# A change to a kernel

A Trainium2 kernel in Tile. Each change is traced through the code before it is run; then its result is given, and at the end why.

## The kernel

This version passes the check below.

~~~python
import math
import numpy as np
import concourse.bass as bass
import concourse.tile as tile
from concourse import bass_isa, mybir
from concourse._compat import with_exitstack
from concourse.masks import make_identity
F32 = mybir.dt.float32
I32 = mybir.dt.int32
U32 = mybir.dt.uint32
AF = mybir.ActivationFunctionType
ALU = mybir.AluOpType
AX = mybir.AxisListType
PSUM = bass.MemoryType.PSUM
DRAM = bass.MemoryType.DRAM
P = 128
LN_EPS = 1e-5
RMS_EPS = 1e-6
HEADS = 16
ROPE_BASE = 10000.0
CAP = 0.125
def _drain(gen):
    for _ in gen:
        pass
@with_exitstack
def scan_layer(ctx, tc, x, x1_dram, a_log, dskip, xpT, dtT, dtb, ident):
    nc = tc.nc
    B, L, D = x.shape
    N = a_log.shape[1]
    R, E = dtT.shape[0], xpT.shape[1]
    ND = D // P
    NT = L // P
    LH = 512
    NH = L // LH
    TH = LH // P
    S = 32
    NS = P // S
    G = 2
    AHEAD_V, AHEAD_A, AHEAD_T, BEHIND = 8, 5, 2, 6
    TD = TH // 2
    assert ND == NS
    const = ctx.enter_context(tc.tile_pool(name="s_const", bufs=1))
    pool = ctx.enter_context(tc.tile_pool(name="s_pool", bufs=2))
    small = ctx.enter_context(tc.tile_pool(name="s_small", bufs=2))
    dram = ctx.enter_context(tc.tile_pool(name="s_dram", bufs=2, space=DRAM))
    psy = ctx.enter_context(tc.tile_pool(name="s_psy", bufs=1, space=PSUM))
    psm = ctx.enter_context(tc.tile_pool(name="s_psm", bufs=4, space=PSUM))
    xp_sb = const.tile([P, ND, E], F32, tag="xp_sb", name="xp_sb")
    nc.sync.dma_start(xp_sb, xpT.rearrange("(c p) e -> p c e", p=P))
    dt_sb = const.tile([E + 1, D], F32, tag="dt_sb", name="dt_sb")
    nc.vector.memset(dt_sb, 0.0)
    nc.scalar.dma_start(dt_sb[:R, :], dtT)
    nc.scalar.dma_start(dt_sb[E : E + 1, :], dtb.rearrange("(o d) -> o d", o=1))
    xps = []
    for i in range(2):
        t = const.tile([E + 1, LH], F32, tag=f"xp{i}", name=f"xp{i}")
        nc.vector.memset(t[E : E + 1, :], 1.0)
        xps.append(t)
    a_sb = const.tile([P, ND, N], F32, tag="a_sb", name="a_sb")
    nc.sync.dma_start(a_sb, a_log.rearrange("(c p) n -> p c n", p=P))
    nc.scalar.activation(a_sb, a_sb, AF.Exp)
    nc.vector.tensor_scalar(a_sb, a_sb, -1.0, None, ALU.mult)
    d_row = const.tile([ND, P], F32, tag="d_row", name="d_row")
    nc.sync.dma_start(d_row, dskip.rearrange("(c p) -> c p", p=P))
    d_ps = psm.tile([P, 512], F32, tag="m", name="d_ps")
    nc.tensor.matmul(d_ps[:, :ND], d_row, ident[:ND, :ND], start=True, stop=True)
    d_col = const.tile([P, ND], F32, tag="d_col", name="d_col")
    nc.vector.tensor_copy(d_col, d_ps[:, :ND])
    eye = const.tile([P, S], F32, tag="eye", name="eye")
    for i in range(NS):
        r = slice(i * S, (i + 1) * S)
        nc.vector.tensor_copy(eye[r, :], ident[r, i * S : (i + 1) * S])
    skip = const.tile([P, ND, S], F32, tag="skip", name="skip")
    for dc in range(ND):
        nc.vector.tensor_scalar(skip[:, dc, :], eye, d_col[:, dc : dc + 1], None, ALU.mult)
    xt, norm, ready, carry, rows_c = {}, {}, {}, {}, {}
    def load(b):
        xt[b] = pool.tile([P, NT, D], F32, tag="xt", name=f"xt_{b}")
        for q in range(NH):
            nc.sync.dma_start(
                xt[b][:, q * TH : (q + 1) * TH, :],
                x[b, q * LH : (q + 1) * LH, :].rearrange("(c p) d -> p c d", p=P),
            )
    clock = [0]
    def until(k):
        while clock[0] < k:
            yield
    def stats(b):
        st = small.tile([P, NT, nc.vector.BN_STATS_DIM], F32, tag="st", name=f"st_{b}")
        mv = small.tile([P, NT, nc.vector.BN_AGGR_DIM], F32, tag="mv", name=f"mv_{b}")
        rstd = small.tile([P, NT], F32, tag="rstd", name=f"rstd_{b}")
        off = small.tile([P, NT], F32, tag="off", name=f"off_{b}")
        for c in range(NT):
            yield from until(36 + 2 * c)
            nc.vector.bn_stats(st[:, c, :], xt[b][:, c, :])
            nc.vector.bn_aggr(mv[:, c, :], st[:, c, :])
        nc.vector.tensor_scalar(rstd, mv[:, :, 1], LN_EPS, None, ALU.add)
        yield from until(56)
        nc.scalar.activation(rstd, rstd, AF.Sqrt)
        yield from until(59)
        nc.vector.reciprocal(rstd, rstd)
        nc.vector.scalar_tensor_tensor(off, mv[:, :, 0], -1.0, rstd, ALU.mult, ALU.mult)
        norm[b] = (rstd, off)
    def bank(name):
        return psm.tile([P, 512], F32, tag="m", name=name)
    def prep(b, half):
        s = f"{b}_{half}"
        rstd, off = norm[b]
        u = pool.tile([P, TH, D], F32, tag="u", bufs=1, name=f"u_{s}")
        for c in range(TH):
            yield from until(1 + c)
            q = half * TH + c
            nc.scalar.activation(
                u[:, c, :], xt[b][:, q, :], AF.Identity,
                bias=off[:, q : q + 1], scale=rstd[:, q : q + 1],
            )
        uT = pool.tile([P, ND, LH], F32, tag="uT", name=f"uT_{s}")
        for c in range(TH):
            yield from until(10 + 2 * c)
            tp = bank(f"tpu_{s}_{c}").rearrange("p (c f) -> p c f", c=ND)
            for dc in range(ND):
                nc.tensor.transpose(tp[:, dc, :], u[:, c, dc * P : (dc + 1) * P], ident)
            yield from until(11 + 2 * c)
            nc.scalar.copy(uT[:, :, c * P : (c + 1) * P], tp)
        yield from until(19)
        pp = bank(f"pp_{s}")
        for dc in range(ND):
            yield from until(19 + dc // 2)
            nc.tensor.matmul(
                pp[:E, :], xp_sb[:, dc, :], uT[:, dc, :], start=(dc == 0), stop=(dc == ND - 1)
            )
        yield from until(21)
        xp = xps[half % 2]
        nc.scalar.copy(xp[:E, :], pp[:E, :])
        yield from until(22)
        bc = dram.tile([N, LH], F32, tag="bc", name=f"bc_{s}")
        nc.sync.dma_start(bc, xp[R + N : E, :])
        rows_c[halves.index((b, half))] = bc
        tb = bank(f"tb_{s}")[:, : TH * 2 * N].rearrange("p (c e) -> p c e", c=TH)
        for c in range(TH):
            nc.tensor.transpose(
                tb[:, c, :], xp[R:E, c * P : (c + 1) * P], ident[R:E, R:E]
            )
        yield from until(23)
        bT = small.tile([P, TH, N], F32, tag="bT", name=f"bT_{s}")
        nc.scalar.copy(bT, tb[:, :, :N])
        delta = pool.tile([P, ND, LH], F32, tag="delta", name=f"delta_{s}")
        rest = pool.tile([P, ND, LH], F32, tag="rest", bufs=1, name=f"rest_{s}")
        def softplus(dc, k):
            yield from until(k)
            z = bank(f"z_{s}_{dc}")
            e, t = delta[:, dc, :], rest[:, dc, :]
            nc.tensor.matmul(z, dt_sb[:, dc * P : (dc + 1) * P], xp, start=True, stop=True)
            yield from until(k + 1)
            nc.scalar.activation(e, z, AF.Abs)
            nc.scalar.activation(e, e, AF.Exp, scale=-1.0)
            yield from until(k + 2)
            nc.vector.scalar_tensor_tensor(t, z, 0.0, e, ALU.max, ALU.add)
            yield from until(k + 3)
            w = bank(f"w_{s}_{dc}")
            nc.scalar.add(w, e, 1.0)
            yield from until(k + 4)
            nc.vector.scalar_tensor_tensor(
                t, w, 1.0, t, ALU.subtract, ALU.subtract, reverse1=True
            )
        under = [softplus(dc, 24 + 3 * dc) for dc in range(ND)]
        while under:
            for one in list(under):
                if next(one, "end") == "end":
                    under.remove(one)
            if under:
                yield
        yield from until(39)
        nc.scalar.activation(delta, delta, AF.Ln, bias=1.0)
        for dc in range(0, ND, 2):
            yield from until(41 + dc)
            nc.gpsimd.tensor_tensor(
                delta[:, dc : dc + 2, :], delta[:, dc : dc + 2, :], rest[:, dc : dc + 2, :], ALU.add
            )
        du = pool.tile([P, TH, D], F32, tag="du", name=f"du_{s}")
        for c in range(TH):
            yield from until(47 + 2 * c)
            tp = bank(f"tpd_{s}_{c}")
            for dc in range(ND):
                nc.tensor.transpose(
                    tp[:, dc * P : (dc + 1) * P], delta[:, dc, c * P : (c + 1) * P], ident
                )
            yield from until(48 + 2 * c)
            nc.vector.tensor_tensor(du[:, c, :], tp, u[:, c, :], ALU.mult)
        ready[b, half] = (uT, delta, du, bT)
    def finish(b, half, ys):
        s = f"{b}_{half}"
        xh = xt[b][:, half * TH : (half + 1) * TH, :].rearrange(
            "p c (j i r) -> p c j i r", i=NS, r=S
        )
        yield from until(BEHIND + 1)
        yT = []
        for i in range(NS):
            yT.append(pool.tile([P, LH], F32, tag="yT", bufs=4, name=f"yT_{s}_{i}"))
            nc.scalar.copy(yT[i], ys[i])
        for i in range(NS):
            yield from until(BEHIND + 3 + 2 * i)
            tp = bank(f"tpy_{s}_{i}").rearrange("p (c f) -> p c f", c=TH)
            for c in range(TH):
                nc.tensor.transpose(tp[:, c, :], yT[i][:, c * P : (c + 1) * P], ident)
            yield from until(BEHIND + 4 + 2 * i)
            xd = xh[:, :, :, i, :]
            nc.vector.tensor_tensor(
                xd, xd, tp.rearrange("p c (j r) -> p c j r", r=S), ALU.add
            )
        nc.sync.dma_start(
            x1_dram[b][:, half * TH : (half + 1) * TH, :],
            xt[b][:, half * TH : (half + 1) * TH, :],
        )
    halves = [(b, half) for b in range(B) for half in range(NH)]
    per_half = N * ND
    total = len(halves) * per_half
    live = {}
    def at(g):
        h, k = divmod(g, per_half)
        return (h, *divmod(k, ND))
    def scaled(g):
        h, n, k = at(g)
        _, _, du, bT = live[h]
        if k == 0:
            v_of[h, n] = (
                pool.tile([P, TD, P], F32, tag="dg", bufs=3, name=f"dg_{h}_{n}"),
                pool.tile([P, TD, D], F32, tag="v", bufs=3, name=f"v_{h}_{n}"),
            )
        c, j = k // 2 + TD * (k % 2), k // 2
        out, src = (v_of[h, n][1], du[:, c, :]) if k % 2 else (v_of[h, n][0], ident)
        nc.scalar.activation(out[:, j, :], src, AF.Copy, scale=bT[:, c, n : n + 1])
    def decays(g):
        h, n, dc = at(g)
        if dc == 0:
            da_of[h, n] = pool.tile([P, ND, LH], F32, tag="da", bufs=4, name=f"da_{h}_{n}")
        nc.scalar.activation(
            da_of[h, n][:, dc, :], live[h][1][:, dc, :], AF.Exp, scale=a_sb[:, dc, n : n + 1]
        )
    def turn(g):
        h, n, dc = at(g)
        db = bank(f"db_{h}_{n}_{dc}")
        dg, v = v_of[h, n]
        ch = slice(dc * P, (dc + 1) * P)
        for c in range(TH):
            out = db[:, c * P : (c + 1) * P]
            if c < TD:
                nc.tensor.matmul(out, live[h][2][:, c, ch], dg[:, c, :], start=True, stop=True)
            else:
                nc.tensor.transpose(out, v[:, c - TD, ch], ident)
        db_of[g] = db
        if dc == ND - 1:
            del v_of[h, n]
    def recur(g):
        h, n, dc = at(g)
        b, half = halves[h]
        if half == 0 and n == 0 and dc == 0:
            carry[b] = small.tile([P, ND, N], F32, tag="carry", name=f"carry_{b}")
        da = da_of[h, n]
        nc.vector.tensor_tensor_scan(
            da[:, dc, :], da[:, dc, :], db_of.pop(g),
            carry[b][:, dc, n : n + 1] if half else 0.0, ALU.mult, ALU.add,
        )
    def kept(g):
        h, n, dc = at(g)
        b, half = halves[h]
        if dc == ND - 1 and half + 1 < NH:
            nc.scalar.copy(carry[b][:, :, n], da_of[h, n][:, :, LH - 1])
    def weighed(g):
        h, n, dc = at(g)
        if dc % 2 == 0:
            return
        if n % G == 0 and dc == 1:
            ct_of[h] = ct_next.pop((h, n))
        hc = pool.tile([P, 2, LH], F32, tag="hc", bufs=6, name=f"hc_{h}_{n}_{dc}")
        nc.gpsimd.tensor_tensor(
            hc, da_of[h, n][:, dc - 1 : dc + 1, :],
            ct_of[h][:, n % G, :].unsqueeze(1).to_broadcast([P, 2, LH]), ALU.mult,
        )
        hc_of[h, n, dc - 1] = (hc, 0)
        hc_of[h, n, dc] = (hc, 1)
    def fetch(h, n):
        t = pool.tile([P, G, LH], F32, tag="ct", bufs=4, name=f"ct_{h}_{n}")
        nc.sync.dma_start(t, rows_c[h][n : n + G, :].partition_broadcast(P))
        ct_next[h, n] = t
    def tiles(ys, weights, rows, start, stop):
        for i in range(NS):
            r = slice(i * S, (i + 1) * S)
            for j in range(ND):
                nc.tensor.matmul(
                    ys[i][j * S : (j + 1) * S, :], weights(r, j), rows(r, j),
                    start=start, stop=stop, tile_position=(i * S, j * S),
                )
    def summed(g):
        h, n, dc = at(g)
        if dc < ND - 1:
            return
        if n == 0:
            ys_of[h] = [
                psy.tile([P, LH], F32, tag=f"y{i}", name=f"y{i}_{h}") for i in range(NS)
            ]
            uT = live[h][0]
            tiles(ys_of[h], lambda r, j: skip[r, j, :], lambda r, j: uT[r, j, :], True, False)
        hcs = [hc_of.pop((h, n, j)) for j in range(ND)]
        tiles(
            ys_of[h], lambda r, j: eye[r, :], lambda r, j: hcs[j][0][r, hcs[j][1], :],
            False, n == N - 1,
        )
    v_of, da_of, db_of, hc_of, ct_of, ct_next, ys_of = {}, {}, {}, {}, {}, {}, {}
    with tc.manual_schedule():
        load(0)
        clock[0] = per_half
        _drain(stats(0))
        _drain(prep(*halves[0]))
        live[0] = ready.pop(halves[0])
        for n in range(0, 2 * G, G):
            fetch(0, n)
        running = []
        for g in range(-AHEAD_V, total + per_half // 2):
            clock[0] = g % per_half if g >= 0 else 0
            if g % per_half == 0 and 0 <= g <= total:
                h = g // per_half
                if h + 1 < len(halves):
                    running.append(prep(*halves[h + 1]))
            if 0 <= g + AHEAD_V < total:
                h = (g + AHEAD_V) // per_half
                if h not in live:
                    live[h] = ready.pop(halves[h])
                scaled(g + AHEAD_V)
            if 0 <= g + AHEAD_A < total:
                decays(g + AHEAD_A)
            if 0 <= g + AHEAD_T < total:
                turn(g + AHEAD_T)
            if 0 <= g - 3 < total:
                kept(g - 3)
            if 0 <= g - BEHIND < total:
                summed(g - BEHIND)
            if 0 <= g < total:
                h, n, dc = at(g)
                recur(g)
                weighed(g)
                b, half = halves[h]
                if dc == 2 and n % G == 0:
                    k, m = divmod(h * N + n + 2 * G, N)
                    if k < len(halves):
                        fetch(k, m)
                if half == 0 and dc == 0 and b + 1 < B:
                    if n == 5:
                        load(b + 1)
                    if n == 8:
                        running.append(stats(b + 1))
            k = g - BEHIND
            if k >= 0 and k % per_half == per_half - 1 and k < total:
                h = k // per_half
                live.pop(h)
                running.append(finish(*halves[h], ys_of.pop(h)))
            for one in list(running):
                if next(one, "end") == "end":
                    running.remove(one)
        assert not running
@with_exitstack
def ffn_layer(
    ctx, tc, x1_dram, mask, pos, router_w, router_b, wq, wk, wv, wo, w1, w2, ln1, ln2, out, ident
):
    nc = tc.nc
    B, L, D = out.shape
    MB, _, MS, _ = mask.shape
    F = w1.shape[1]
    ND, NT, NF = D // P, L // P, F // P
    K = int(CAP * L)
    KC = K - 1
    H = HEADS
    HD = D // H
    HH = HD // 2
    RG = P // HD
    UP = F // 512
    PERIOD = 28
    assert K == P and RG * ND == H and UP == 4
    const = ctx.enter_context(tc.tile_pool(name="f_const", bufs=1))
    keep = ctx.enter_context(tc.tile_pool(name="f_keep", bufs=2))
    row = ctx.enter_context(tc.tile_pool(name="f_row", bufs=2))
    small = ctx.enter_context(tc.tile_pool(name="f_small", bufs=3))
    dram = ctx.enter_context(tc.tile_pool(name="f_dram", bufs=2, space=DRAM))
    psm = ctx.enter_context(tc.tile_pool(name="f_psm", bufs=4, space=PSUM))
    pst = ctx.enter_context(tc.tile_pool(name="f_pst", bufs=2, space=PSUM))
    psa = ctx.enter_context(tc.tile_pool(name="f_psa", bufs=1, space=PSUM))
    x1_rows = [x1_dram[b].rearrange("p c d -> (p c) d") for b in range(B)]
    out_rows = out.rearrange("b l d -> (b l) d")
    mask_rows = mask.rearrange("m o q (r k) -> (m o q r) k", k=L)
    rows_per_query = MS // L
    x1_of = {}
    def load(b, q, tag):
        if (tag, b, q) in x1_of or not 0 <= b < B:
            return
        x1_of[tag, b, q] = keep.tile([P, 2, D], F32, tag=tag, bufs=3, name=f"{tag}_{b}_{q}")
        nc.sync.dma_start(x1_of[tag, b, q], x1_dram[b][:, q : q + 2, :])
    for q in (0, 2, 4):
        load(0, q, "x1a")
    rw = const.tile([P, D], F32, tag="rw", name="rw")
    nc.sync.dma_start(rw, router_w.rearrange("d o -> (o d)").partition_broadcast(P))
    rb = const.tile([P, 1], F32, tag="rb", name="rb")
    nc.sync.dma_start(rb, router_b.partition_broadcast(P))
    gains = const.tile([ND, 2, P], F32, tag="gains", name="gains")
    for i, g in enumerate((ln1, ln2)):
        nc.sync.dma_start(gains[:, i, :], g.rearrange("(c p) -> c p", p=P))
    slot_no = const.tile([P, P], F32, tag="slot_no", name="slot_no")
    nc.gpsimd.iota(
        slot_no, pattern=[[1, P]], base=0, channel_multiplier=0,
        allow_small_or_imprecise_dtypes=True,
    )
    earlier = const.tile([P, P], F32, tag="earlier", name="earlier")
    nc.vector.memset(earlier, 1.0)
    nc.gpsimd.affine_select(
        out=earlier, in_=earlier, compare_op=ALU.is_gt, fill=0.0, base=0,
        pattern=[[-1, P]], channel_multiplier=1,
    )
    inv = const.tile([P, HH], F32, tag="inv", name="inv")
    freq = np.float32(1) / np.float32(ROPE_BASE) ** (
        np.arange(0, HD, 2, dtype=np.float32) / np.float32(HD)
    )
    for i in range(HH):
        nc.vector.memset(inv[:, i : i + 1], float(freq[i]))
    pos_i = const.tile([MB * NT, P], I32, tag="pos_i", name="pos_i")
    for m in range(MB):
        nc.sync.dma_start(
            pos_i[m * NT : (m + 1) * NT, :], pos[m, 0:L].rearrange("(c p) -> c p", p=P)
        )
    pos_r = const.tile([MB * NT, P], F32, tag="pos_r", name="pos_r")
    nc.vector.tensor_copy(pos_r, pos_i)
    pos_ps = pst.tile([P, 512], F32, tag="tp", name="pos_ps")
    nc.tensor.transpose(pos_ps[:, : MB * NT], pos_r, ident[: MB * NT, : MB * NT])
    pos_f = const.tile([P, MB, NT], F32, tag="pos_f", name="pos_f")
    nc.vector.tensor_copy(pos_f.rearrange("p m c -> p (m c)"), pos_ps[:, : MB * NT])
    POS, WT, TOK, ROW, RSTD, OFF, SIDE = range(7)
    sides = []
    for i in range(3):
        t = const.tile([P, NT, SIDE], F32, tag=f"side{i}", name=f"side{i}")
        nc.gpsimd.iota(
            t[:, :, TOK], pattern=[[P, NT]], base=0, channel_multiplier=1,
            allow_small_or_imprecise_dtypes=True,
        )
        nc.gpsimd.iota(
            t[:, :, ROW], pattern=[[1, NT]], base=0, channel_multiplier=NT,
            allow_small_or_imprecise_dtypes=True,
        )
        sides.append(t)
    w_pad = []
    for i in range(2):
        t = const.tile([P, P], F32, tag=f"w_pad{i}", name=f"w_pad{i}")
        nc.vector.memset(t, 0.0)
        w_pad.append(t)
    proj = {}
    for name, wt in (("wq", wq), ("wk", wk), ("wv", wv), ("wo", wo)):
        proj[name] = const.tile([P, ND, D], F32, tag=name, name=f"{name}_sb")
        nc.scalar.dma_start(proj[name], wt.rearrange("(c p) e -> p c e", p=P))
    w1_sb = const.tile([P, ND, F], F32, tag="w1", name="w1_sb")
    w2_sb = const.tile([P, NF, D], F32, tag="w2", name="w2_sb")
    for c in range(ND):
        nc.scalar.dma_start(w1_sb[:, c, :], w1[c * P : (c + 1) * P, :])
    for c in range(0, NF, ND):
        nc.scalar.dma_start(
            w2_sb[:, c : c + ND, :],
            w2[c * P : (c + ND) * P, :].rearrange("(c p) e -> p c e", p=P),
        )
    gain = const.tile([P, 2, ND], F32, tag="gain", name="gain")
    for i in range(2):
        g_ps = pst.tile([P, 512], F32, tag="tp", name=f"g_ps{i}")
        nc.tensor.transpose(g_ps[:, :ND], gains[:, i, :], ident[:ND, :ND])
        nc.vector.tensor_copy(gain[:, i, :], g_ps[:, :ND])
    rw_sum = const.tile([P, 1], F32, tag="rw_sum", name="rw_sum")
    nc.vector.tensor_reduce(rw_sum, rw, AX.X, ALU.add)
    two_pi = 2.0 * math.pi
    pi_1 = 6.28125
    pi_2 = float(np.round((two_pi - pi_1) * 2.0**19) / 2.0**19)
    pi_3 = two_pi - pi_1 - pi_2
    magic = 12582912.0
    pi_in = 3.1415925
    clock = [0]
    w_row_of, keeping, picked, attended = {}, {}, {}, {}
    def until(k):
        while clock[0] < k:
            yield
    def turned(src, name):
        tp = pst.tile([P, ND, P], F32, tag="tp", name=f"tp_{name}")
        for c in range(ND):
            nc.tensor.transpose(tp[:, c, :], src[:, c * P : (c + 1) * P], ident)
        return tp
    def taken(ps, name, tag, bufs=1):
        t = row.tile(list(ps.shape), F32, tag=tag, bufs=bufs, name=name)
        nc.scalar.copy(t, ps)
        return t
    def gained(ps, i, name, tag):
        t = row.tile([P, ND, P], F32, tag=tag, bufs=1, name=name)
        nc.vector.tensor_tensor(
            t, ps, gain[:, i, :].unsqueeze(2).to_broadcast([P, ND, P]), ALU.mult
        )
        return t
    def rmsnormed(src, name):
        hn = row.tile([P, D], F32, tag="hn", name=f"hn_{name}")
        ss = small.tile([P, 1], F32, tag="ss", name=f"ss_{name}")
        nc.scalar.activation(hn, src, AF.Square, accum_out=ss)
        nc.vector.tensor_scalar(ss, ss, 1.0 / D, RMS_EPS, ALU.mult, ALU.add)
        nc.scalar.activation(ss, ss, AF.Sqrt)
        nc.vector.reciprocal(ss, ss)
        nc.scalar.activation(hn, src, AF.Copy, scale=ss)
        return hn
    def bc(t, shape):
        return t.unsqueeze(1).to_broadcast(shape)
    def scores(b):
        side, wp = sides[b % 3], w_pad[b % 2]
        w_col = wp[:, :NT]
        st = small.tile([P, NT, nc.vector.BN_STATS_DIM], F32, tag="st", name=f"st_{b}")
        mv = small.tile([P, NT, nc.vector.BN_AGGR_DIM], F32, tag="mv", name=f"mv_{b}")
        xd = small.tile([P, NT], F32, tag="xd", name=f"xd_{b}")
        for c in range(NT):
            yield from until(c if c < 6 else c + 7)
            if c == 2:
                load(b, 6, "x1a")
            x1 = x1_of["x1a", b, c // 2 * 2][:, c % 2, :]
            nc.vector.bn_stats(st[:, c, :], x1)
            nc.vector.bn_aggr(mv[:, c, :], st[:, c, :])
            xw = row.tile([P, D], F32, tag="tmp", name=f"xw_{b}_{c}")
            nc.vector.scalar_tensor_tensor(
                xw, x1, 1.0, rw, ALU.mult, ALU.mult, accum_out=xd[:, c : c + 1]
            )
        yield from until(19)
        rstd, off = side[:, :, RSTD], side[:, :, OFF]
        var = small.tile([P, NT], F32, tag="var", name=f"var_{b}")
        nc.vector.tensor_scalar(var, mv[:, :, 1], LN_EPS, None, ALU.add)
        nc.scalar.activation(var, var, AF.Sqrt)
        yield from until(20)
        nc.vector.reciprocal(rstd, var)
        nc.vector.scalar_tensor_tensor(off, mv[:, :, 0], -1.0, rstd, ALU.mult, ALU.mult)
        nc.vector.tensor_tensor(xd, xd, rstd, ALU.mult)
        nc.vector.scalar_tensor_tensor(xd, off, rw_sum, xd, ALU.mult, ALU.add)
        nc.vector.tensor_scalar(w_col, xd, rb, None, ALU.add)
        nc.vector.tensor_copy(side[:, :, WT], w_col)
        nc.vector.tensor_copy(side[:, :, POS], pos_f[:, min(b, MB - 1), :])
        yield from until(22)
        wt_ps = pst.tile([P, 512], F32, tag="tp", name=f"wt_ps_{b}")
        nc.tensor.transpose(wt_ps[:, :P], wp, ident)
        w_t = small.tile([NT, P], F32, tag="w_t", bufs=1, name=f"w_t_{b}")
        nc.scalar.copy(w_t, wt_ps[:NT, :P])
        w_dram = dram.tile([NT, P], F32, tag="w_dram", name=f"w_dram_{b}")
        nc.sync.dma_start(w_dram, w_t)
        w_row_of[b] = keep.tile([P, L], F32, tag="w_row", bufs=1, name=f"w_row_{b}")
        nc.sync.dma_start(
            w_row_of[b], w_dram.rearrange("c p -> (c p)").partition_broadcast(P)
        )
    def select(b):
        mb = min(b, MB - 1)
        side = sides[b % 3]
        w_row, w_col = w_row_of.pop(b), side[:, :, WT]
        cnt = small.tile([P, 3, NT], F32, tag="cnt", name=f"cnt_{b}")
        nc.vector.memset(cnt, 0.0)
        for c in range(NT):
            yield from until(c)
            mine = w_col[:, c : c + 1]
            lo, hi = c * P, (c + 1) * P
            junk = row.tile([P, L], mybir.dt.bfloat16, tag="junk", bufs=1, name=f"junk_{b}_{c}")
            if c:
                nc.vector.tensor_scalar(
                    junk[:, :lo], w_row[:, :lo], mine, None, ALU.is_ge, ALU.add,
                    accum_out=cnt[:, 0, c : c + 1],
                )
            nc.vector.tensor_scalar(
                junk[:, lo:], w_row[:, lo:], mine, None, ALU.is_gt, ALU.add,
                accum_out=cnt[:, 1, c : c + 1],
            )
            tie = row.tile([P, P], F32, tag="tie", bufs=1, name=f"tie_{b}_{c}")
            nc.vector.scalar_tensor_tensor(
                tie, w_row[:, lo:hi], mine, earlier, ALU.is_equal, ALU.mult,
                accum_out=cnt[:, 2, c : c + 1],
            )
        rank = small.tile([P, NT], F32, tag="rank", name=f"rank_{b}")
        nc.vector.tensor_tensor(rank, cnt[:, 0, :], cnt[:, 1, :], ALU.add)
        nc.vector.tensor_tensor(rank, rank, cnt[:, 2, :], ALU.add)
        yield from until(8)
        sel = keep.tile([P, NT, P], F32, tag="sel", bufs=1, name=f"sel_{b}")
        for c in range(NT):
            nc.vector.tensor_scalar(
                sel[:, c, :], slot_no, rank[:, c : c + 1], None, ALU.is_equal
            )
        thr_p = small.tile([P, NT], F32, tag="thr_p", name=f"thr_p_{b}")
        thr_s = small.tile([P, 1], F32, tag="thr_s", name=f"thr_s_{b}")
        thr = small.tile([P, 1], F32, tag="thr", name=f"thr_{b}")
        nc.vector.tensor_tensor(thr_p, sel[:, :, KC], w_col, ALU.mult)
        nc.vector.tensor_reduce(thr_s, thr_p, AX.X, ALU.add)
        nc.gpsimd.partition_all_reduce(thr, thr_s, P, bass_isa.ReduceOp.add)
        yield from until(10)
        sd_ps = pst.tile([P, 512], F32, tag="tp", name=f"sd_ps_{b}")
        for c in range(NT):
            nc.tensor.matmul(
                sd_ps[:, :SIDE], sel[:, c, :], side[:, c, :], start=(c == 0), stop=(c == NT - 1)
            )
        sd = small.tile([P, SIDE], F32, tag="sd", name=f"sd_{b}")
        nc.scalar.copy(sd, sd_ps[:, :SIDE])
        yield from until(12)
        at_f = small.tile([P, 3], F32, tag="at_f", name=f"at_f_{b}")
        at = small.tile([P, 3], U32, tag="at", name=f"at_{b}")
        nc.vector.tensor_scalar(
            at_f[:, 0:1], sd[:, TOK : TOK + 1], float(rows_per_query),
            float(mb * MS * rows_per_query), ALU.mult, ALU.add,
        )
        nc.vector.tensor_copy(at_f[:, 1:2], sd[:, ROW : ROW + 1])
        nc.vector.tensor_scalar(at_f[:, 2:3], sd[:, TOK : TOK + 1], float(b * L), None, ALU.add)
        nc.vector.tensor_copy(at, at_f)
        m_rows = row.tile([P, L], F32, tag="m_rows", bufs=1, name=f"m_rows_{b}")
        nc.gpsimd.indirect_dma_start(
            m_rows, None, mask_rows, bass.IndirectOffsetOnAxis(ap=at[:, 0:1], axis=0)
        )
        x1_sel = row.tile([P, D], F32, tag="x1_sel", bufs=1, name=f"x1_sel_{b}")
        nc.gpsimd.indirect_dma_start(
            x1_sel, None, x1_rows[b], bass.IndirectOffsetOnAxis(ap=at[:, 1:2], axis=0)
        )
        rest = small.tile([P, NT], F32, tag="rest", name=f"rest_{b}")
        by = small.tile([P, NT], F32, tag="by", name=f"by_{b}")
        plus = small.tile([P, NT], F32, tag="plus", name=f"plus_{b}")
        nc.vector.tensor_scalar(rest, w_col, thr, None, ALU.is_le)
        nc.vector.tensor_tensor(by, rest, side[:, :, RSTD], ALU.mult)
        nc.vector.tensor_scalar(by, by, 1.0, None, ALU.add)
        nc.vector.tensor_tensor(plus, rest, side[:, :, OFF], ALU.mult)
        keeping[b] = (by, plus)
        yield from until(15)
        ang = small.tile([P, HH], F32, tag="ang", name=f"ang_{b}")
        turn = small.tile([P, HH], F32, tag="turn", name=f"turn_{b}")
        trig = small.tile([P, 3, HH], F32, tag="trig", name=f"trig_{b}")
        nc.vector.tensor_scalar(ang, inv, sd[:, POS : POS + 1], None, ALU.mult)
        nc.vector.tensor_scalar(turn, ang, 1.0 / two_pi, magic, ALU.mult, ALU.add)
        nc.vector.tensor_scalar(turn, turn, magic, None, ALU.subtract)
        for part in (pi_1, pi_2, pi_3):
            nc.vector.scalar_tensor_tensor(ang, turn, -part, ang, ALU.mult, ALU.add)
        nc.vector.tensor_scalar(ang, ang, -pi_in, pi_in, ALU.max, ALU.min)
        nc.vector.scalar_tensor_tensor(turn, ang, -1.0, ang, ALU.mult, ALU.max)
        nc.vector.tensor_scalar(turn, turn, -1.0, math.pi / 2, ALU.mult, ALU.add)
        yield from until(19)
        mT = row.tile([P, NT, P], F32, tag="mT", bufs=1, name=f"mT_{b}")
        for q in range(0, NT, 4):
            tp = turned(m_rows[:, q * P : (q + 4) * P], f"m_{b}_{q}")
            nc.scalar.copy(mT[:, q : q + 4, :], tp)
        yield from until(20)
        xs = keep.tile([P, D], F32, tag="xs", bufs=3, name=f"xs_{b}")
        nc.scalar.activation(
            xs, x1_sel, AF.Identity, bias=sd[:, OFF : OFF + 1], scale=sd[:, RSTD : RSTD + 1]
        )
        yield from until(20)
        ms_ps = pst.tile([P, 512], F32, tag="tp", name=f"ms_ps_{b}")
        for c in range(NT):
            nc.tensor.matmul(
                ms_ps[:, :P], mT[:, c, :], sel[:, c, :], start=(c == 0), stop=(c == NT - 1)
            )
        yield from until(21)
        hn = rmsnormed(xs, f"hn_{b}")
        ms = small.tile([P, P], F32, tag="ms", name=f"ms_{b}")
        nc.scalar.copy(ms, ms_ps[:, :P])
        yield from until(25)
        nc.scalar.activation(trig[:, 0, :], turn, AF.Sin)
        nc.scalar.activation(trig[:, 1, :], ang, AF.Sin)
        yield from until(26)
        nc.vector.tensor_scalar(trig[:, 2, :], trig[:, 1, :], -1.0, None, ALU.mult)
        yield from until(24)
        hnT = gained(turned(hn, f"hn_{b}"), 0, f"hnT_{b}", "hnT")
        picked[b] = (xs, sd, at, ms, trig, hnT)
    def keep_others(b):
        by, plus = keeping.pop(b)
        for q in range(0, NT, 2):
            yield from until(1 + q if q < 6 else 18)
            if q == 2:
                load(b, 6, "x1b")
            x1 = x1_of.pop(("x1b", b, q))
            for c in range(2):
                nc.scalar.activation(
                    x1[:, c, :], x1[:, c, :], AF.Identity,
                    bias=plus[:, q + c : q + c + 1], scale=by[:, q + c : q + c + 1],
                )
            nc.sync.dma_start(
                out[b, q * P : (q + 2) * P, :].rearrange("(c p) d -> p c d", p=P), x1
            )
    def attention(b):
        xs, sd, at, ms, trig, hnT = picked.pop(b)
        def projected(name, k):
            ps = psm.tile([P, D], F32, tag="mm", name=f"{name}_ps_{b}")
            for c in range(ND):
                yield from until(k + c // 2)
                nc.tensor.matmul(
                    ps, hnT[:, c, :], proj[name][:, c, :], start=(c == 0), stop=(c == ND - 1)
                )
            return ps
        rotated = []
        def rotate(name, ps):
            r = row.tile([P, H, 2, HH], F32, tag="tmp", name=f"rot_{name}_{b}")
            t = row.tile([P, H, 2, HH], F32, tag="pre", name=f"pre_{name}_{b}")
            q = ps.rearrange("p (h s f) -> p h s f", h=H, s=2)
            for half in range(2):
                nc.vector.tensor_tensor(
                    r[:, :, half, :], q[:, :, 1 - half, :],
                    bc(trig[:, 2 - half, :], [P, H, HH]), ALU.mult,
                )
            nc.vector.tensor_tensor(
                t.rearrange("p h s f -> p (h s) f"), ps.rearrange("p (h f) -> p h f", f=HH),
                bc(trig[:, 0, :], [P, 2 * H, HH]), ALU.mult,
            )
            nc.vector.tensor_tensor(t, t, r, ALU.add)
            return t.rearrange("p h s f -> p (h s f)")
        q_ps = yield from projected("wq", 1)
        yield from until(3)
        q = rotate("wq", q_ps)
        k_ps = yield from projected("wk", 3)
        yield from until(5)
        k = rotate("wk", k_ps)
        v_ps = yield from projected("wv", 5)
        yield from until(7)
        qT = taken(turned(q, f"q_{b}"), f"qT_{b}", "qT")
        v = taken(v_ps, f"v_{b}", "v")
        yield from until(8)
        kT = taken(turned(k, f"k_{b}"), f"kT_{b}", "kT")
        a_of = []
        for g in range(0, RG, 2):
            yield from until(9 + g // 2)
            sc = [psm.tile([P, ND, P], F32, tag="mm", name=f"sc_{b}_{g + i}") for i in range(2)]
            for c in range(ND):
                for i in range(2):
                    rows = slice((g + i) * HD, (g + i + 1) * HD)
                    nc.tensor.matmul(
                        sc[i][:, c, :KC], qT[rows, c, :], kT[rows, c, :KC], start=True, stop=True
                    )
            for i in range(2):
                a = row.tile([P, ND, P], F32, tag="a", bufs=4, name=f"a_{b}_{g + i}")
                ak = a[:, :, :KC]
                nc.vector.scalar_tensor_tensor(
                    ak, sc[i][:, :, :KC], 1.0 / math.sqrt(HD), bc(ms[:, :KC], [P, ND, KC]),
                    ALU.mult, ALU.add,
                )
                mx = small.tile([P, ND], F32, tag="mx", name=f"mx_{b}_{g + i}")
                sm = small.tile([P, ND], F32, tag="sm", name=f"sm_{b}_{g + i}")
                nc.vector.tensor_reduce(mx, ak, AX.X, ALU.max, negate=True)
                for c in range(ND):
                    nc.scalar.activation(
                        ak[:, c, :], ak[:, c, :], AF.Exp, bias=mx[:, c : c + 1],
                        accum_out=sm[:, c : c + 1],
                    )
                a_of.append((a, ak, sm))
        aT = []
        for g in range(RG):
            a, ak, sm = a_of[g]
            yield from until(11 + g)
            nc.vector.reciprocal(sm, sm)
            nc.vector.tensor_tensor(
                ak, ak, sm.unsqueeze(2).to_broadcast([P, ND, KC]), ALU.mult
            )
            yield from until(12 + g)
            tp = pst.tile([P, ND, P], F32, tag="tp", name=f"tp_a_{b}_{g}")
            for c in range(ND):
                nc.tensor.transpose(tp[:KC, c, :], a[:, c, :KC], ident)
            t = row.tile([P, ND, P], F32, tag="aT", bufs=4, name=f"aT_{b}_{g}")
            nc.scalar.copy(t[:KC], tp[:KC])
            aT.append(t)
        yield from until(16)
        o_ps = psa.tile([P, ND, P], F32, tag="o", name=f"o_ps_{b}")
        for c in range(ND):
            for g in range(RG):
                head = c * RG + g
                nc.tensor.matmul(
                    o_ps[g * HD : (g + 1) * HD, c, :], v[:KC, head * HD : (head + 1) * HD],
                    aT[g][:KC, c, :], start=True, stop=True,
                )
        oT = taken(o_ps, f"oT_{b}", "hnT")
        at_ps = psm.tile([P, D], F32, tag="mm", name=f"at_ps_{b}")
        for c in range(ND):
            yield from until(17 + c // 2)
            nc.tensor.matmul(
                at_ps, oT[:, c, :], proj["wo"][:, c, :], start=(c == 0), stop=(c == ND - 1)
            )
        yield from until(19)
        nc.vector.tensor_tensor(xs, xs, at_ps, ALU.add)
        h2 = rmsnormed(xs, f"h2_{b}")
        yield from until(23)
        h2T = gained(turned(h2, f"h2_{b}"), 1, f"h2T_{b}", "qT")
        attended[b] = (xs, sd, at, h2T)
    def feed(b):
        xs, sd, at, h2T = attended.pop(b)
        gT = {}
        def unit(f):
            up = psm.tile([P, 512], F32, tag="mm", name=f"up_{b}_{f}")
            for c in range(ND):
                yield from until(2 * f + c // 2)
                nc.tensor.matmul(
                    up, h2T[:, c, :], w1_sb[:, c, f * 512 : (f + 1) * 512],
                    start=(c == 0), stop=(c == ND - 1),
                )
            g = row.tile([P, 512], F32, tag="g", name=f"g_{b}_{f}")
            nc.scalar.activation(g, up, AF.Gelu_apprx_tanh)
            yield from until(2 * f + 3)
            gT[f] = taken(turned(g, f"g_{b}_{f}"), f"gT_{b}_{f}", "gT", 4)
        units = [unit(f) for f in range(UP)]
        while units:
            for one in list(units):
                if next(one, "end") == "end":
                    units.remove(one)
            if units:
                yield
        ff_ps = psa.tile([P, D], F32, tag="ff", name=f"ff_ps_{b}")
        todo = [(f, c) for f in range(UP) for c in range(4)]
        plan = {9: 1, 11: 2, 13: 1, 14: 1, 15: 1, 16: 1, 17: 1, 19: 3, 20: 3, 21: 2}
        assert sum(plan.values()) == len(todo)
        for k in sorted(plan):
            yield from until(k)
            for _ in range(plan[k]):
                f, c = todo.pop(0)
                nc.tensor.matmul(
                    ff_ps, gT[f][:, c, :], w2_sb[:, f * 4 + c, :],
                    start=(f == 0 and c == 0), stop=(f == UP - 1 and c == 3),
                )
        yield from until(24)
        nc.vector.tensor_tensor(xs, xs, ff_ps, ALU.add)
        nc.vector.tensor_scalar(xs, xs, sd[:, WT : WT + 1], None, ALU.mult)
        nc.gpsimd.indirect_dma_start(
            out_rows, bass.IndirectOffsetOnAxis(ap=at[:KC, 2:3], axis=0), xs[:KC, :], None,
            compute_op=ALU.add,
        )
    with tc.manual_schedule():
        for p in range(-2, B + 1):
            stages = [
                stage(b)
                for stage, b in (
                    (feed, p - 1), (attention, p), (keep_others, p), (select, p + 1),
                    (scores, p + 2),
                )
                if 0 <= b < B
            ]
            for k in range(PERIOD):
                clock[0] = k
                if k in (12, 14, 18):
                    load(p + 3, (12, 14, 18).index(k) * 2, "x1a")
                if k in (13, 15, 21):
                    load(p + 1, (13, 15, 21).index(k) * 2, "x1b")
                for g in list(stages):
                    if next(g, "end") == "end":
                        stages.remove(g)
            assert not stages
_INS = [
    "x", "a_log", "dskip", "xpT", "dtT", "dtb", "mask", "pos", "router_w", "router_b",
    "wq", "wk", "wv", "wo", "w1", "w2", "ln1", "ln2",
]
@with_exitstack
def build(ctx, tc, ins, out):
    nc = tc.nc
    B, L, D = ins["x"].shape
    const = ctx.enter_context(tc.tile_pool(name="const", bufs=1))
    dram = ctx.enter_context(tc.tile_pool(name="dram", bufs=1, space=DRAM))
    ident = const.tile([P, P], F32, tag="ident", name="ident")
    make_identity(nc, ident)
    x1_dram = [
        dram.tile([P, L // P, D], F32, tag=f"x1_{b}", name=f"x1_{b}") for b in range(B)
    ]
    scan_layer(
        tc, ins["x"], x1_dram, ins["a_log"], ins["dskip"], ins["xpT"], ins["dtT"], ins["dtb"], ident
    )
    ffn_layer(
        tc, x1_dram, ins["mask"], ins["pos"], ins["router_w"], ins["router_b"], ins["wq"],
        ins["wk"], ins["wv"], ins["wo"], ins["w1"], ins["w2"], ins["ln1"], ins["ln2"], out, ident,
    )
def kernel(**inputs):
    import concourse.bacc as bacc
    from concourse.bass_utils import run_bass_kernel_spmd
    given = {k: np.asarray(v) for k, v in inputs.items()}
    a, f = "L0_attn_", "L0_ffn_"
    arrays = {
        "x": given[a + "x"],
        "a_log": given[a + "A_log"],
        "dskip": given[a + "D"],
        "xpT": np.ascontiguousarray(given[a + "x_proj_w"].T),
        "dtT": np.ascontiguousarray(given[a + "dt_proj_w"].T),
        "dtb": given[a + "dt_proj_b"],
        "mask": given[f + "attention_mask"],
        "pos": given[f + "position_ids"],
        "router_w": given[f + "router_w"],
        "router_b": given[f + "router_b"],
    }
    for name in ("wq", "wk", "wv", "wo", "w1", "w2", "ln1", "ln2"):
        arrays[name] = given[f + name]
    arrays = {f"in_{k}": np.ascontiguousarray(v) for k, v in arrays.items()}
    nc = bacc.Bacc("TRN2", target_bir_lowering=False, num_devices=1)
    ins = {
        k: nc.dram_tensor(
            f"in_{k}", arrays[f"in_{k}"].shape, mybir.dt.from_np(arrays[f"in_{k}"].dtype),
            kind="ExternalInput",
        ).ap()
        for k in _INS
    }
    shape = given[a + "x"].shape
    out = nc.dram_tensor("out_0", shape, F32, kind="ExternalOutput").ap()
    with tile.TileContext(nc) as tc:
        build(tc, ins, out)
    r = run_bass_kernel_spmd(nc, [arrays], core_ids=[0])
    return r.results[0]["out_0"]
~~~

## The check

Each version is built for the chip and then run in the instruction-level simulator with its race detector on. The run must end, and the outputs must be finite and agree with the reference within bounds. A version can fail by a data race, a semaphore race, a deadlock, NaN or inf, wrong values, a read of memory that it has not written, or a refusal by the build. The simulator fills memory that was never written with NaN and refuses most reads of bytes that still belong to an earlier tile. Tile gives a tile its slot at its first write; tiles of one tag take their slots in the order in which the code first writes them, while other ready work may be reordered; a deadlock over slots is found when the kernel is built.

## Change 1, to the kernel above

~~~diff
--- before.py
+++ after.py
@@ -36,8 +36,9 @@
     S = 32
     NS = P // S
     G = 2
-    AHEAD_V, AHEAD_A, AHEAD_T, BEHIND = 8, 5, 2, 6
-    TD = TH // 2
+    AHEAD_D, AHEAD_V, AHEAD_A, AHEAD_T, BEHIND, LN_AT = 12, 8, 5, 2, 6, 40
+    TD = 2
+    DIAG = (2, 1)
     assert ND == NS
     const = ctx.enter_context(tc.tile_pool(name="s_const", bufs=1))
     pool = ctx.enter_context(tc.tile_pool(name="s_pool", bufs=2))
@@ -51,11 +52,8 @@
     nc.vector.memset(dt_sb, 0.0)
     nc.scalar.dma_start(dt_sb[:R, :], dtT)
     nc.scalar.dma_start(dt_sb[E : E + 1, :], dtb.rearrange("(o d) -> o d", o=1))
-    xps = []
-    for i in range(2):
-        t = const.tile([E + 1, LH], F32, tag=f"xp{i}", name=f"xp{i}")
-        nc.vector.memset(t[E : E + 1, :], 1.0)
-        xps.append(t)
+    xp = const.tile([E + 1, LH], F32, tag="xp", name="xp")
+    nc.vector.memset(xp[E : E + 1, :], 1.0)
     a_sb = const.tile([P, ND, N], F32, tag="a_sb", name="a_sb")
     nc.sync.dma_start(a_sb, a_log.rearrange("(c p) n -> p c n", p=P))
     nc.scalar.activation(a_sb, a_sb, AF.Exp)
@@ -73,6 +71,18 @@
     skip = const.tile([P, ND, S], F32, tag="skip", name="skip")
     for dc in range(ND):
         nc.vector.tensor_scalar(skip[:, dc, :], eye, d_col[:, dc : dc + 1], None, ALU.mult)
+    eps = const.tile([P, 1], F32, tag="eps", name="eps")
+    nc.vector.memset(eps, LN_EPS)
+    zero = pool.tile([P, TD, P], F32, tag="dg", bufs=4, name="zero")
+    nc.vector.memset(zero, 0.0)
+    fields = []
+    for i in range(2):
+        f = dram.tile([N, P * (TD * P + 1)], F32, tag=f"field{i}", bufs=1, name=f"field{i}")
+        nc.scalar.dma_start(
+            f[:, : P * TD * P].rearrange("n (p r) -> p n r", r=TD * P),
+            zero.rearrange("p c q -> p (c q)").unsqueeze(1).to_broadcast([P, N, TD * P]),
+        )
+        fields.append(f)
     xt, norm, ready, carry, rows_c = {}, {}, {}, {}, {}
     def load(b):
         xt[b] = pool.tile([P, NT, D], F32, tag="xt", name=f"xt_{b}")
@@ -91,14 +101,14 @@
         rstd = small.tile([P, NT], F32, tag="rstd", name=f"rstd_{b}")
         off = small.tile([P, NT], F32, tag="off", name=f"off_{b}")
         for c in range(NT):
-            yield from until(36 + 2 * c)
+            yield from until(24 + 2 * c)
             nc.vector.bn_stats(st[:, c, :], xt[b][:, c, :])
             nc.vector.bn_aggr(mv[:, c, :], st[:, c, :])
-        nc.vector.tensor_scalar(rstd, mv[:, :, 1], LN_EPS, None, ALU.add)
-        yield from until(56)
-        nc.scalar.activation(rstd, rstd, AF.Sqrt)
-        yield from until(59)
-        nc.vector.reciprocal(rstd, rstd)
+        yield from until(LN_AT)
+        nc.scalar.activation(rstd, mv[:, :, 1], AF.Ln, bias=eps)
+        yield from until(LN_AT + 1)
+        nc.scalar.activation(rstd, rstd, AF.Exp, scale=-0.5)
+        yield from until(LN_AT + 3)
         nc.vector.scalar_tensor_tensor(off, mv[:, :, 0], -1.0, rstd, ALU.mult, ALU.mult)
         norm[b] = (rstd, off)
     def bank(name):
@@ -130,12 +140,17 @@
                 pp[:E, :], xp_sb[:, dc, :], uT[:, dc, :], start=(dc == 0), stop=(dc == ND - 1)
             )
         yield from until(21)
-        xp = xps[half % 2]
         nc.scalar.copy(xp[:E, :], pp[:E, :])
         yield from until(22)
         bc = dram.tile([N, LH], F32, tag="bc", name=f"bc_{s}")
         nc.sync.dma_start(bc, xp[R + N : E, :])
-        rows_c[halves.index((b, half))] = bc
+        h = halves.index((b, half))
+        rows_c[h] = bc
+        for c in range(TD):
+            nc.sync.dma_start(
+                fields[h % 2].rearrange("n (p r) -> n p r", r=TD * P + 1)[:, :, c * P],
+                xp[R : R + N, c * P : (c + 1) * P],
+            )
         tb = bank(f"tb_{s}")[:, : TH * 2 * N].rearrange("p (c e) -> p c e", c=TH)
         for c in range(TH):
             nc.tensor.transpose(
@@ -170,10 +185,10 @@
                     under.remove(one)
             if under:
                 yield
-        yield from until(39)
+        yield from until(LN_AT)
         nc.scalar.activation(delta, delta, AF.Ln, bias=1.0)
         for dc in range(0, ND, 2):
-            yield from until(41 + dc)
+            yield from until(LN_AT + 2 + dc)
             nc.gpsimd.tensor_tensor(
                 delta[:, dc : dc + 2, :], delta[:, dc : dc + 2, :], rest[:, dc : dc + 2, :], ALU.add
             )
@@ -219,17 +234,26 @@
     def at(g):
         h, k = divmod(g, per_half)
         return (h, *divmod(k, ND))
+    def diagonals(g):
+        h, n, k = at(g)
+        if k == 0:
+            m = DIAG[n % 2]
+            dg_of[h, n] = pool.tile([P, TD, P], F32, tag="dg", bufs=4, name=f"dg_{h}_{n}")
+            nc.sync.dma_start(
+                dg_of[h, n][:, :m, :],
+                fields[h % 2][n, : P * TD * P].rearrange("(p c q) -> p c q", c=TD, q=P)[:, :m, :],
+            )
     def scaled(g):
         h, n, k = at(g)
         _, _, du, bT = live[h]
+        m = DIAG[n % 2]
         if k == 0:
-            v_of[h, n] = (
-                pool.tile([P, TD, P], F32, tag="dg", bufs=3, name=f"dg_{h}_{n}"),
-                pool.tile([P, TD, D], F32, tag="v", bufs=3, name=f"v_{h}_{n}"),
-            )
-        c, j = k // 2 + TD * (k % 2), k // 2
-        out, src = (v_of[h, n][1], du[:, c, :]) if k % 2 else (v_of[h, n][0], ident)
-        nc.scalar.activation(out[:, j, :], src, AF.Copy, scale=bT[:, c, n : n + 1])
+            v_of[h, n] = pool.tile([P, TH - 1, D], F32, tag="v", bufs=3, name=f"v_{h}_{n}")
+        c = m + k if m == 1 else m + k // 2
+        if c < TH and (m == 1 or k % 2 == 0):
+            nc.scalar.activation(
+                v_of[h, n][:, c - m, :], du[:, c, :], AF.Copy, scale=bT[:, c, n : n + 1]
+            )
     def decays(g):
         h, n, dc = at(g)
         if dc == 0:
@@ -240,17 +264,17 @@
     def turn(g):
         h, n, dc = at(g)
         db = bank(f"db_{h}_{n}_{dc}")
-        dg, v = v_of[h, n]
+        dg, v, m = dg_of[h, n], v_of[h, n], DIAG[n % 2]
         ch = slice(dc * P, (dc + 1) * P)
         for c in range(TH):
             out = db[:, c * P : (c + 1) * P]
-            if c < TD:
+            if c < m:
                 nc.tensor.matmul(out, live[h][2][:, c, ch], dg[:, c, :], start=True, stop=True)
             else:
-                nc.tensor.transpose(out, v[:, c - TD, ch], ident)
+                nc.tensor.transpose(out, v[:, c - m, ch], ident)
         db_of[g] = db
         if dc == ND - 1:
-            del v_of[h, n]
+            del v_of[h, n], dg_of[h, n]
     def recur(g):
         h, n, dc = at(g)
         b, half = halves[h]
@@ -306,7 +330,8 @@
             ys_of[h], lambda r, j: eye[r, :], lambda r, j: hcs[j][0][r, hcs[j][1], :],
             False, n == N - 1,
         )
-    v_of, da_of, db_of, hc_of, ct_of, ct_next, ys_of = {}, {}, {}, {}, {}, {}, {}
+    dg_of, v_of, da_of, db_of = {}, {}, {}, {}
+    hc_of, ct_of, ct_next, ys_of = {}, {}, {}, {}
     with tc.manual_schedule():
         load(0)
         clock[0] = per_half
@@ -316,12 +341,14 @@
         for n in range(0, 2 * G, G):
             fetch(0, n)
         running = []
-        for g in range(-AHEAD_V, total + per_half // 2):
+        for g in range(-AHEAD_D, total + per_half // 2):
             clock[0] = g % per_half if g >= 0 else 0
             if g % per_half == 0 and 0 <= g <= total:
                 h = g // per_half
                 if h + 1 < len(halves):
                     running.append(prep(*halves[h + 1]))
+            if 0 <= g + AHEAD_D < total:
+                diagonals(g + AHEAD_D)
             if 0 <= g + AHEAD_V < total:
                 h = (g + AHEAD_V) // per_half
                 if h not in live:
@@ -345,9 +372,9 @@
                     if k < len(halves):
                         fetch(k, m)
                 if half == 0 and dc == 0 and b + 1 < B:
+                    if n == 4:
+                        load(b + 1)
                     if n == 5:
-                        load(b + 1)
-                    if n == 8:
                         running.append(stats(b + 1))
             k = g - BEHIND
             if k >= 0 and k % per_half == per_half - 1 and k < total:
~~~

### Trace

1. Hunks in order.
- Constants: `AHEAD_D` 12, `LN_AT` 40, `TD` 2, `DIAG = (2, 1)`.
- `xps` (two tiles) becomes one `xp`.
- `eps` is added. `zero` is added (tag "dg", bufs 4). Two DRAM tiles `field0`/`field1` are added and filled by scalar-queue DMAs.
- `stats` begins at clock 24, with Ln/Exp replacing Sqrt/reciprocal.
- `prep` writes B rows into `fields[h % 2]` with a strided DMA.
- The Ln and the gpsimd adds move by one clock.
- `diagonals` is new. `scaled` and `turn` split chunks by `m`. Tag "v" grows to TH-1 = 3 chunks.
- The loop starts at -12. `load(b + 1)` moves from n 5 to n 4, and `stats` from n 8 to n 5.

2. Sizes. ND = NS = 4 by the assert. The ffn assert K == P with CAP 0.125 gives L = 1024, so NT = 8, NH = 2, TH = 4. N is taken as 16, so per_half = 64, which agrees with clocks up to 59 in the old code. B is not printed.

3. Field geometry. A row has 128·257 = 32896 elements, of which 32768 are zeroed. Element (p, c, q=p) sits at p·256 + c·128 + p = 257p + 128c. The write view, r = 257, column `c * P`, hits exactly that. The largest is 127·257 + 128 = 32767, inside the zeroed part. The last 128 elements are never read.

4. Does the zero fill agree in shape? The output is `"n (p r) -> p n r"`, [128, 16, 256]. The input is `to_broadcast([P, N, TD * P])`, [128, 16, 256]. Element counts are equal (524288), and all values are zero, so the order cannot alter the data. Whether the builder demands equal shapes is not shown by the printed lines, and the Trainium skill does not say. The shapes are equal here, so this is no build risk.

5. Matmul use: `matmul(out, du[:, c, ch], dg[:, c, :])` gives du[q, ch]·B[q], as before. `xp[R : R + N]` holds B, and C still goes to `bc`. The values are right.

6. Field reuse. prep(h+1) writes the field of parity h+1 at clock 22 of half h. The last `diagonals` of h-1 is traced at clock 60-12 = 48 of that half h-1, so it precedes. The reads for h+1 start at clock 52 of half h. These are Tile DRAM tiles, so the dependencies are traced in this order. The queue alone does not order these DMAs, but Tile's waits on DMA completion do. Closed.

7. "dg" slots. dg n is written at 4n-12 and last read at 4n+1 (`turn`, dc 3). dg n+4 comes at 4n+4. `zero` occupies the first slot, and the fourth diagonal tile takes it after the fill DMAs. No inversion.

8. "v" writes. m = 2: k 0 → c 2, k 2 → c 3. m = 1: k 0,1,2 → c 1,2,3, and k 3 gives c 4 and is skipped. The last write is traced at 4n-6 and the first read at 4n-2. v n+3 is at 4n+4, after the release at 4n+1. `turn` reads `c - m` in 0..1 or 0..2, all written.

9. Single `xp`. It is written at clock 21 and read by softplus matmuls at 24 to 33, and the next copy is a half later. The ones row survives, since only `xp[:E]` is copied. Closed.

10. Space, taking R = 32, E = 64. s_pool: xt 32768, u 8192, uT 16384, delta 16384, rest 8192, du 16384, yT 8192, dg 4096, v 18432, da 32768, hc 24576, ct 16384; sum 202752. Constants with ident: 1024+2048+2048+256+512+32+128+512+32+512 = 7104. s_small: 384+128+64+64+512+512 = 1664. The total is 211520 against about 212,800 (about 208 KiB), so it fits with about 1,300 bytes left.

11. Stats. exp(-0.5·ln(var+eps)) equals the reciprocal root, and `eps` is memset before. bn work ends at 24+14 = 38 and Ln is at 40. `norm[b + 1]` is set at 43, before prep of b+1 at the next half. The `[P,1]` bias is legal on ScalarE.

12. Moved load: is the `xt` slot free? Tag "xt" has 2 slots, so `xt[b+1]` takes the slot of `xt[b-1]`. The last users of `xt[b-1]` are in `finish(b-1, 1)`. That generator is appended when g-6 is the last index of its half, that is, clock 5 of half (b, 0). Its steps are `until(BEHIND + 1)` = 7, then for i = 3 `until(BEHIND + 3 + 2*i)` = 15 and `until(BEHIND + 4 + 2*i)` = 16. At clock 16 it adds into `xd`, then issues `nc.sync.dma_start(x1_dram[b]..., xt[b]...)`.

13. The new load is at n == 4, dc == 0, which is also clock 16. In one trip of the g loop, `load(b + 1)` is called before `for one in list(running)`. So at b = 1, the first DMA into `xt_2` is traced on the sync queue before the final add into `xt_0` and its store, which is also on the sync queue. The load must wait for the release of `xt_0`, the release needs that store, and the store stands behind the load in the same queue under `tc.manual_schedule()`. This is a cycle. The old place, n == 5, was clock 20, after 16.

14. When does it bite? It needs b ≥ 1 and b + 1 < B, so B ≥ 3. At b = 0 both slots are fresh. B is not printed, but `sides[b % 3]` with three tiles, and stages spanning p-1 to p+2, suggest B of at least 3. A scheduler free to hoist the store would escape the cycle, but the block is manual.

15. Other places: `load`'s stats read at 24 follows the load at 16, and the gpsimd adds end at 44, before du at 47. Both hold.

16. Weighing. The xt slot inversion is certain on every run if B ≥ 3 and manual order is kept. Forecast: the build finds a slot deadlock at `xt_2`.

Verdict before the run: it deadlocks (chance of passing: 32 in 100).

### Result

The version deadlocked.

~~~text
DeadlockException: Deadlock detected!
Tile xt_2_2695 (needed by I-2696, InstDMACopy from kernel.py::90) is waiting for a slot of tag 'xt' of pool 's_pool' (bufs=2); all of that tag's slots are held by xt_0_136, xt_1_554.
Tile db_2_7_0_2875 (needed by I-2876, InstMatmult from kernel.py::272) is waiting for a slot of tag 'm' of pool 's_psm' (bufs=4); all of that tag's slots are held by db_2_6_1_2819, db_2_6_2_2836, db_2_6_3_2847, z_1_1_0_2842.
If the tiles on a line above must be live at the same time, raise bufs= for their tag or give some of them another tag.
  line 920, in kernel: with tile.TileContext(nc) as tc:
~~~

## Trying a fix

Step 13 found this: `xt_2` waits on the slots held by `xt_0` and `xt_1`, because `load(2)` precedes `finish(0, 1)`'s clock-16 store. `db_2_7_0` is likely stalled downstream through `stats(2)`. The load must be traced after that store and before clock 24.

~~~diff
--- before.py
+++ after.py
@@ -372,8 +372,8 @@
                     if k < len(halves):
                         fetch(k, m)
-                if half == 0 and dc == 0 and b + 1 < B:
-                    if n == 4:
+                if half == 0 and b + 1 < B:
+                    if n == 4 and dc == 1:
                         load(b + 1)
-                    if n == 5:
+                    if n == 5 and dc == 0:
                         running.append(stats(b + 1))
             k = g - BEHIND
~~~

At clock 17 the load follows the last add and store of `xt_0`, so its slot wait points only at earlier work. Stats still start at clock 24, after it. No space or tile count changes. What remains is a fault the deadlock hid: the zero fill, or the strided writes into the fields. The zeros are all alike and both transfers passed tracing, so a pass is likely. Chance of passing: 85 in 100.

The patched version passed the check.

The pass confirms that a load traced after the store clears the build, with the field transfers and `stats` kept as changed; the version was not run on a chip. The patch cures the fault: it changes the order itself and gives up one clock of the load's lead. Calling `load(b + 1)` at clock 16 after `for one in list(running)` is another place the code allows. No field transfer was tested alone.

## Why change 1 failed

Rule: under `tc.manual_schedule()` the last use of the tile whose slot is taken must not stand behind the new tile's first write, neither in one queue, as here, nor through a chain of waits over several queues. It follows from the code and the message. Before the change, `if n == 5:` put `load(b + 1)` at clock 20, four clocks after the last step of `finish`.

On a chip. The build stops while the instructions are being ordered, so no program exists and nothing reaches a chip.

The trace in hindsight. Steps 12 and 13 decided it, and both hold.

Step 15 placed the stats read correctly but did not follow it into the Vector queue, so the jam of tag `m` went unnamed. Step 14 inferred B of at least 3 from `sides[b % 3]`, which was a guess; the name `xt_2` confirms it. Step 10 rests on a guessed R and E, and step 2 on a guessed N. The patched version keeps the zero-fill DMA and passes, so the build accepts it.

To carry over. When a prefetch into a rotating tag is moved earlier under a manual schedule, compare its clock, and its place within the same trip, with the last use of the tile whose slot it takes, here a store. Do this for the first index at which the slots are all in use, here `xt_2`.
